# A change to a kernel

A Trainium2 kernel in raw Bass. Each change is traced through the code before it is run; then its result is given, and at the end why.

## The inputs

From the reference program:

~~~python
kernel_name = 'mk_lm_tower_d2_tok_ids512_r4_b8dcfc'
~~~

The reference program's inputs, by name, type and shape:

~~~text
x: int32 [2, 1024]
L0_tok_emb_2: float32 [25000, 128]
L0_tok_emb_3: float32 [25000, 128]
L0_tok_emb_4: float32 [25000, 128]
L0_tok_proj_w: float32 [128, 384]
L0_tok_proj_b: float32 [128]
L0_attn_W_Q: float32 [8, 128, 16]
L0_attn_W_K: float32 [8, 128, 16]
L0_attn_W_V: float32 [8, 128, 16]
L0_attn_W_G: float32 [128, 128]
L0_attn_W_O: float32 [128, 128]
L0_attn_gn_weight: float32 [128]
L0_attn_gn_bias: float32 [128]
L0_ffn_Wr: float32 [8, 128]
L0_ffn_br: float32 [8]
L0_ffn_W1: float32 [8, 128, 256]
L0_ffn_b1: float32 [8, 256]
L0_ffn_W2: float32 [8, 256, 128]
L0_ffn_b2: float32 [8, 128]
L1_attn_Wq: float32 [8, 128, 128]
L1_attn_bq: float32 [8, 128]
L1_attn_Wk: float32 [8, 128, 128]
L1_attn_bk: float32 [8, 128]
L1_attn_Wv: float32 [8, 128, 128]
L1_attn_bv: float32 [8, 128]
L1_attn_Wo: float32 [1024, 128]
L1_ffn_gamma_norm: float32 [128]
L1_ffn_Wq_w: float32 [128, 16384]
L1_ffn_Wq_b: float32 [16384]
L1_ffn_Wkv_w: float32 [128, 2048]
L1_ffn_Wkv_b: float32 [2048]
L1_ffn_aw1_w: float32 [1024, 100]
L1_ffn_aw1_b: float32 [100]
L1_ffn_aw2_w: float32 [100, 100]
L1_ffn_aw2_b: float32 [100]
L1_ffn_wz_g1: float32 [16384]
L1_ffn_wz_w1: float32 [16384, 256]
L1_ffn_wz_b1: float32 [256]
L1_ffn_wz_g2: float32 [256]
L1_ffn_wz_w2: float32 [256, 128]
L1_ffn_wz_b2: float32 [128]
~~~

## The kernel

This version passes the check below. Parts that the changes do not touch are left out, as marked.

~~~python
from contextlib import ExitStack
import numpy as np
import concourse.bass as bass
from concourse import mybir
F32 = mybir.dt.float32
F32R = mybir.dt.float32r
PARTS = ((0, 0), (0, 1), (1, 0))
BF16 = mybir.dt.bfloat16
I32 = mybir.dt.int32
U32 = mybir.dt.uint32
ALU = mybir.AluOpType
ACT = mybir.ActivationFunctionType
AX = mybir.AxisListType
P = 128
B, S, D = 2, 1024, 128
NT = B * S // P
TB = S // P
BANK = 512
H = 8
DH = D // H
VOCAB = 25000
# ... lines 22 to 29 stand in the diff
DMA_SEMS = ("_in", "_loaded", "gathered", "stored")
GAMMAS = (1.0 - np.exp(np.linspace(np.log(1.0 / 32), np.log(1.0 / 128), H))).astype(np.float32)
class Chain:
    def __init__(self, eng, sem, base=0):
        self.eng, self.sem, self.base, self.n = eng, sem, base, 0
# ... lines 35 to 41 left out
class Core:
    def __init__(self, nc, ctx, tag):
        self.nc, self.ctx, self.tag, self.sems, self.primed = nc, ctx, tag, [], []
    def sb(self, name, shape, dt=F32):
        return self.ctx.enter_context(self.nc.sbuf_tensor(f"{self.tag}_{name}", shape, dt))
    def ps(self, name, shape):
        return self.ctx.enter_context(self.nc.psum_tensor(f"{self.tag}_{name}", shape, F32))
    def sem(self, name):
        if not self.sems:
            self.ctx.callback(self.clear)
        self.sems.append(self.nc.alloc_semaphore(f"{self.tag}_{name}"))
        if not name.rstrip("0123456789").endswith(DMA_SEMS):
            self.primed.append(self.sems[-1])
        return self.sems[-1]
    def start(self):
        engines = (self.nc.sync, self.nc.gpsimd, self.nc.vector, self.nc.tensor, self.nc.scalar)
        for n, sem in enumerate(self.primed):
# ... lines 59 to 64 left out
    def __init__(self, core, h, ident, xT, psT, l2=False, xr=None, room=None, lift=None):
        self.nc, self.h, self.ident, self.xT, self.psT, self.l2 = core.nc, h, ident, xT, psT, l2
        self.xr, self.lift = xr, lift
# ... lines 68 to 76 left out
        self.root = core.sem("norm_root")
        self.centred = core.sem("norm_centred")
        self.scaled = core.sem("norm_scaled")
        self.turned = core.sem("norm_turned")
# ... lines 81 to 85 left out
        tot, mean, var, root, inv, norm = (self.stat[:, i, :] for i in range(6))
# ... lines 87 to 130 left out
        var, root, norm = self.stat[:, 2, :], self.stat[:, 3, :], self.stat[:, 5, :]
# ... lines 132 to 136 left out
        nc.scalar.activation(root, var, ACT.Sqrt, bias=self.eps[:], scale=1.0 / D).then_inc(self.root, 1)
# ... lines 138 to 171 left out
        rows = m.sb("rows", [P, NT, 3, D])
        rowsM = m.sb("rowsM", [P, 2, 3, D])
        rowsT = m.sb("rowsT", [P, 2, 3, D])
        ps_t = m.ps("ps_t", [P, 2, BANK])
        ps_h = m.ps("ps_h", [P, 2, BANK])
# ... lines 177 to 179 left out
        masked, turned, rows_ready, projected, h_ready = (
            m.sem(n) for n in ("masked", "turned", "rows_ready", "projected", "h_ready"))
# ... lines 182 to 265 left out
    h, ident, xT = keep["h"], keep["ident"], keep["xT"]
    U = B * H
    K = U * TB
# ... lines 269 to 276 left out
        norm = Norm(m, h, ident, xT, psT, room=[room[:, i * NT * D:(i + 1) * NT * D].rearrange("p (t d) -> p t d", t=NT) for i in range(2)])
# ... lines 278 to 283 left out
        xpos, full = (shared[:, i].rearrange("p (a s) -> p a s", a=a) for i, a in ((0, 2), (1, 4)))
# ... lines 285 to 289 left out
        gate = m.sb("gate", [P, NT, D])
# ... lines 291 to 294 left out
        heads = xT[:, 0:S]
# ... lines 296 to 482 left out
            def exponentials(k):
                n, b, hh, i = unit(k)
                e.wait_ge(s["turned"], START + max(0, 2 * (k - 3)))
                e.wait_ge(s["max_ready"], START + k + 1)
                e.activation(probs[:, k % 4], psS[:, k % 2].rearrange("p a b -> p (a b)"), ACT.Exp, bias=negmax[:, i:i + 1],
                             accum_out=totals[:, b, hh, i:i + 1]).then_inc(s["exped"], 1)
# ... lines 489 to 599 left out
def experts(nc, io, keep):
    h, ident, xT = keep["h"], keep["ident"], keep["xT"]
    with ExitStack() as ctx:
        m = Core(nc, ctx, "moe")
        ps_t = m.ps("ps_t", [P, 2, BANK])
        ps_hid = m.ps("ps_hid", [P, 2, 2, BANK])
        ps_out = m.ps("ps_out", [P, 2, 4, D])
        xr = m.sb("xr", [P, 2, B * S], F32R)
        norm = Norm(m, h, ident, xT, ps_t, xr=xr)
# ... lines 609 to 701 left out
        def _(e):
# ... lines 703 to 734 left out
            with e.Fori(0, NC) as q:
                for x in range(E):
                    e.wait_ge(out_ready, START + q * E + (x + 1))
                    e.wait_ge(out_added, START + q * E + x)
                    for j in range(4):
                        hv = h[:, bass.ds(q * 4 + j, 1), :].rearrange("p a d -> p (a d)")
                        add = e.scalar_tensor_tensor(hv, ps_out[:, x % 2, j, :],
# ... lines 742 to 745 left out
    h, ident, xT = keep["h"], keep["ident"], keep["xT"]
    U = B * H
    K = U * TB
# ... lines 749 to 757 left out
        xr = m.sb("xr", [P, 2, NT * P], F32R)
        norm = Norm(m, h, ident, xT, psT, xr=xr, lift=1.0,
                    room=[room[:, i * NT * D:(i + 1) * NT * D].rearrange("p (t d) -> p t d", t=NT) for i in range(2)])
        probsT = m.sb("probsT", [P, 2, TB, S], F32R)
        wqT, wkT, wvT, wo = (m.sb(n, [P, H, D]) for n in ("wqT", "wkT", "wvT", "wo"))
        bq, bk, bv = (m.sb(n, [P, H]) for n in ("bq", "bk", "bv"))
# ... lines 764 to 774 left out
        total = m.sb("total", [P, TB])
# ... lines 776 to 933 left out
            def exponentials(k):
                if k >= 4:
                    e.wait_ge(s["turned"], START + 2 * (k - 3))
                e.wait_ge(s["max_ready"], START + k + 1)
                e.activation(probs[:, k % 4], psS[:, k % 2].rearrange("p a b -> p (a b)"), ACT.Exp, bias=negmax[:, k % TB:k % TB + 1],
                             accum_out=total[:, k % TB:k % TB + 1]).then_inc(s["exped"], 1)
# ... lines 940 to 1039 left out
                for b, c in adds_out(step):
                    add_out(b, c)
# ... lines 1042 to 1048 stand in the diff
        ps_h = m.ps("ps_h", [P, 2, 2, BANK])
        ps_s = m.ps("ps_s", [P, 2, BANK])
        ps_t = m.ps("ps_t", [P, BANK])
        ps_z = m.ps("ps_z", [P, BANK])
        gamma = m.sb("gamma", [P, 1])
        gamma_row = m.sb("gamma_row", [P, P])
        norm = Norm(m, h, ident, xT, ps_s, l2=True)
        xn = norm.xc
        kcT = m.sb("kcT", [P, B * G, L])
        vcT = m.sb("vcT", [P, B * G, L])
        vc = m.sb("vc", [L, 2, B * G, D], F32R)
        xr = m.sb("xr", [P, 2, NT * P], F32R)
        g1 = m.sb("g1", [P, NQ, QH])
        bq = m.sb("bq", [P, NQ, QH])
# ... lines 1063 to 1069 left out
        wq_in = m.sb("wq_in", [P, 2, QH, P])
        w1_in = m.sb("w1_in", [P, 2, QH, FF2])
        wq_loaded = [m.sem(f"wq_loaded{i}") for i in range(2)]
        w1_loaded = [m.sem(f"w1_loaded{i}") for i in range(2)]
        with ExitStack() as early:
# ... lines 1075 to 1112 left out
            def _(e):
                e.dma_start(gamma[:], io["gamma"]).then_inc(gamma_in, 16)
                for dst, src in ((wkT, "WkT"), (aw1, "aw1"), (bk, "bk"), (aw1_b, "aw1_b"), (aw2, "aw2"), (aw2_b, "aw2_b")):
                    e.dma_start(dst[:], io[src]).then_inc(early_in, 16)
                e.dma_start(bq[:], io["bq"]).then_inc(bq_in, 16)
                for dst, src in ((wkv, "Wkv"), (bv_cols, "bv_cols"), (g1, "g1"), (w2, "w2"), (g2, "g2")):
                    e.dma_start(dst[:], io[src]).then_inc(late_in, 16)
                e.dma_start(bv_row[:], io["bv_row"].partition_broadcast(L)).then_inc(late_in, 16)
# ... lines 1121 to 1128 stand in the diff
                nc.gpsimd.memset(ones[:], 1.0).then_inc(pool_ready, 1)
                c.mark(nc.gpsimd.memset(mean_col[:], 1.0 / (G * GH * D)))
                e.wait_ge(bq_in, 16)
                c.mark(nc.gpsimd.tensor_scalar(bq[:], bq[:], 1.0 / D, None, ALU.mult))
                for ch in range(CH):
                    e.wait_ge(norm.xT_ready, START + ch + 1)
# ... lines 1135 to 1240 left out
            def _(e):
# ... lines 1242 to 1256 left out
                def shift(ch):
                    src = spare[ch][:, 0:4 * L].rearrange("p (t l) -> p t l", t=4)
                    e.wait_ge(w_turned, START + ch + 1)
                    c.then(e.tensor_reduce(tk[:, 0, tiles(ch)], src, AX.X, ALU.max))
                    e.tensor_tensor(w_tok[:, tiles(ch)], src, tk[:, 0, tiles(ch)].unsqueeze(2).to_broadcast([P, 4, L]),
                                    ALU.subtract).then_inc(shifted, 1)
# ... lines 1263 to 1266 left out
                def combine(ch):
# ... lines 1268 to 1272 left out
                    for i in range(4):
                        t = 4 * ch + i
                        last = e.scalar_tensor_tensor(w_tok[:, t, :], w_tok[:, t, :], tk[:, 1, t:t + 1], bank(ch)[:, i * L:(i + 1) * L],
# ... lines 1276 to 1314 left out
                for b in range(B):
                    e.wait_ge(v_high, START + b + 1)
                    e.tensor_tensor(vc[:, 1, b * G:(b + 1) * G].rearrange("l g d -> l (g d)"), vc_full[:, b],
                                    vc[:, 0, b * G:(b + 1) * G].rearrange("l g d -> l (g d)").bitcast(F32), ALU.subtract)
# ... lines 1319 to 1336 stand in the diff
            spread = m2.sb("spread", [P, 4, P])
            hT = m2.sb("hT", [P, 2, 2, BANK])
            th = m2.sb("th", [P, 2, BANK])
            pre = m2.sb("pre", [P, 4, D])
# ... lines 1341 to 1361 stand in the diff
            STEPS = 4
# ... lines 1363 to 1369 stand in the diff
            def rooting(n, stage):
                done = []
                for i, (b, c) in enumerate(units):
                    per = 1 if b == 0 else 2 if (c, stage) == (0, "root") else STEPS
                    first = per * (n - when(b, c, stage))
# ... lines 1375 to 1403 stand in the diff
                store(3)
                e.wait_ge(stored, 16 * len(units))
            @block.gpsimd
            def _(e):
                def scale_wq(q):
                    e.wait_ge(wq_loaded[q % 2], 16 * (q // 2 + 1))
                    e.wait_ge(s["wk_made"], START + q)
                    nc.gpsimd.tensor_tensor(wq[:], wq_in[:, q % 2], gamma_row[:].unsqueeze(1).to_broadcast([P, QH, P]),
                                            ALU.mult).then_inc(s["wq_scaled"], 1)
                def centre_wq(q):
                    e.wait_ge(s["wq_mean"], START + q + 1)
# ... lines 1415 to 1436 stand in the diff
                        nc.gpsimd.tensor_tensor(dst, dst, zsq[:, n % 2], ALU.add).then_inc(s["zz_added"], 1)
                def spread_norm(i):
                    e.wait_ge(s["norm_inverted"], START + i + 1)
                    e.wait_ge(s["wide_ready"], START + i)
                    nc.gpsimd.tensor_tensor(spread[:], ident[:].unsqueeze(1).to_broadcast([P, 4, P]),
                                            inv[:, 0].unsqueeze(2).to_broadcast([P, 4, P]), ALU.mult).then_inc(s["spread_ready"], 1)
# ... lines 1443 to 1484 stand in the diff
                    e.wait_ge(s["wq_summed"], START + q + 1)
                    e.scalar_tensor_tensor(wq_sum[:, 1], wq_sum[:, 0], -1.0 / D, bq[:, q % NQ, :],
# ... lines 1487 to 1497 stand in the diff
                    if step == 0:
# ... lines 1499 to 1524 left out
                def scale_h(i, half, bank):
# ... lines 1526 to 1530 left out
                    for f in range(2):
                        last = e.tensor_scalar(hT[:, half, f], hT[:, half, f], b1[:, f:f + 1], None, ALU.add)
                    last.then_inc(s["h_biased"], 1)
                def gate(i, half):
                    e.wait_ge(s["th_ready"], START + i + 1)
                    e.scalar_tensor_tensor(hT[:, half], th[:], 1.0, hT[:, half], ALU.add, ALU.mult).then_inc(s["h1_ready"], 1)
                def project(i, bank):
# ... lines 1538 to 1540 left out
                    for t in range(4):
                        last = e.scalar_tensor_tensor(pre[:, t], bank[:, t * D:(t + 1) * D], inv[:, 1, t:t + 1], b2[:], ALU.mult, ALU.add)
                    last.then_inc(s["pre_ready"], 1)
                def finish(i, b, half):
# ... lines 1545 to 1548 left out
                    e.scalar_tensor_tensor(res[:, half], pre[:], 0.5, h[:, b * TB + 4 * half:b * TB + 4 * half + 4], ALU.mult, ALU.add
                                           ).then_inc(s["res_out"], 1)
# ... lines 1551 to 1563 stand in the diff
                    for i, b, half in due(n, "power"):
                        if b == 0:
                            keep_power(i, side(n, b, half))
                    for i, b, half in due(n, "scale"):
                        if b == 0:
# ... lines 1569 to 1580 stand in the diff
                        if b == 1:
# ... lines 1582 to 1595 left out
                        finish(i, b, half)
# ... lines 1597 to 1609 stand in the diff
                        e.wait_ge(s["zz_added"], START + n - 1)
                    e.activation(zsq[:, n % 2], ps_z[:], ACT.Square).then_inc(s["squared"], 1)
# ... lines 1612 to 1624 stand in the diff
                        e.copy(hT[:, half, f], ps_h[:, f, half, :]).then_inc(s["h_kept"], 1)
                def tanh(i, half):
                    e.wait_ge(s["h_biased"], START + i + 1)
                    e.wait_ge(s["power_made"], START + i)
                    e.activation(th[:], hT[:, half], ACT.Tanh, scale=0.5).then_inc(s["th_ready"], 1)
                def square_h1(i, half):
                    e.wait_ge(s["h1_ready"], START + i + 1)
                    e.activation(th[:], hT[:, half], ACT.Square, scale=FF2 ** -0.5).then_inc(s["h1_squared"], 1)
                def tanh_out(i):
                    e.wait_ge(s["pre_ready"], START + i + 1)
# ... lines 1635 to 1651 stand in the diff
                        tanh(i, half)
                    for i, b, half in due(n, "square"):
                        square_h1(i, half)
                    for i, b, half in due(n, "out_tanh"):
                        tanh_out(i)
# ... lines 1657 to 1666 stand in the diff
                        for i, b, c in due(n, "wide"):
                            e.wait_ge(s["h_scaled"], START + i + 1)
                        for i, b, c in due(n, "power"):
                            e.wait_ge(s["power_kept"], START + i + 1)
# ... lines 1671 to 1712 stand in the diff
                            e.wait_ge(s["attT_ready"], START + n + 1)
# ... lines 1714 to 1730 stand in the diff
                def widen(i, bank):
                    e.wait_ge(s["spread_ready"], START + i + 1)
                    e.matmul(bank, ones[:], spread[:].rearrange("p t m -> p (t m)"), start=True, stop=True).then_inc(s["wide_ready"], 1)
                def power(i, bank):
# ... lines 1735 to 1739 left out
                def result(i, c, bank):
# ... lines 1741 to 1746 left out
                def tail(n):
# ... lines 1748 to 1753 left out
                    for i, b, c in due(n, "result"):
                        if b == 1:
                            e.wait_ge(s["attT_ready"], START + K)
                            e.wait_ge(s["squared"], START + K)
# ... lines 1758 to 1777 stand in the diff
                    if 0 <= n + 1 < K:
# ... lines 1779 to 1786 stand in the diff
    with ExitStack() as ctx:
        sb = lambda name, shape: ctx.enter_context(nc.sbuf_tensor(name, shape, F32))
# ... lines 1789 to 1791 left out
def layout(inputs):
# ... lines 1793 to 1799 left out
    for n, (first, last) in enumerate(((1, 0), (1, 1), (2, 1))):
# ... lines 1801 to 1823 left out
    power = base[:, None] ** (pos[None, :] / 128.0)
# ... lines 1825 to 1827 left out
    for name, scale in (("xpos_q", power), ("xpos_k", 1.0 / power)):
# ... lines 1829 to 1842 left out
    a["aw1"] = f["L1_ffn_aw1_w"].reshape(G, D, L).transpose(1, 0, 2)
# ... lines 1844 to 1853 stand in the diff
    return {k: np.ascontiguousarray(v) for k, v in a.items()}
# ... lines 1855 to 1859 left out
    io = {name: nc.dram_tensor(f"in_{name}", a.shape, mybir.dt.from_np(a.dtype), kind="ExternalInput").ap()
          for name, a in arrays.items()}
# ... lines 1862 to 1865 left out
~~~

## The check

Each version is built for the chip and then run in the instruction-level simulator with its race detector on. The run must end, and the outputs must be finite and agree with the reference within bounds. A version can fail by a data race, a semaphore race, a deadlock, NaN or inf, wrong values, a read of memory that it has not written, or a refusal by the build. The simulator fills memory that was never written with NaN and refuses most reads of bytes that still belong to an earlier tile. The race detector takes semaphore waits and drains, with what follows from them, as order. Queue order serves between TensorE's matmuls and transposes, except in the row-tile case below; on another engine it does not order a compute instruction's write after an earlier compute instruction's read, whatever the distance. It also counts as data races, when nothing orders them, two engines on one PSUM bank and 32-partition quadrant, reads included; two matmuls from different row tiles of one tiling mode into one bank and quadrant; and two Pool instructions in which different Q7 cores both read or both write the same 16 partitions, the cores being counted from each operand's start partition. A wait on an engine's compute instruction covers its earlier compute instructions. Most reads of SBUF or PSUM bytes last written under another tensor's name are refused, padding included.

## Change 1, to the kernel above

~~~diff
--- before.py
+++ after.py
@@ -22,8 +22,10 @@
 E, FH = 8, 256
 G, GH = 8, 16
 L = 100
-QH = 4
-NQ = G * GH // QH
+QH = 5
+NQ = -(-G * GH // QH)
+PART = L // (QH - 1)
+ROWS = L + PART
 FF2 = 2 * D
 START = 1
 SCORE_PARTS = ((0, 0), (0, 1), (1, 0), (1, 1), (0, 2), (2, 0), (1, 2), (2, 1))
@@ -1042,7 +1044,7 @@
 def latent(nc, io, keep):
     h, ident, xT = keep["h"], keep["ident"], keep["xT"]
     HL = QH * L
-    NS = NQ * TB
+    NS = 2 * G * GH
     CH = 4
     with ExitStack() as ctx:
         m = Core(nc, ctx, "lat")
@@ -1121,8 +1123,8 @@
                 e.dma_start(gamma_row[:], io["gamma_row"].partition_broadcast(P)).then_inc(late_in, 16)
                 e.dma_start(b1[:], io["wz_b1"]).then_inc(late_in, 16)
                 e.dma_start(b2[:], io["wz_b2"].partition_broadcast(P)).then_inc(late_in, 16)
-                e.dma_start(wq_in[:, 0], io["wq_quads"][0]).then_inc(wq_loaded[0], 16)
-                e.dma_start(w1_in[:, 0], io["w1_quads"][0]).then_inc(w1_loaded[0], 16)
+                e.dma_start(wq_in[:, 0], io["wq_fives"][0]).then_inc(wq_loaded[0], 16)
+                e.dma_start(w1_in[:, 0], io["w1_fives"][0]).then_inc(w1_loaded[0], 16)
             @block.gpsimd
             def _(e):
                 c = Chain(e, pool_chain)
@@ -1319,18 +1321,18 @@
         with ExitStack() as late:
             m2 = Core(nc, late, "latm")
             K = B * NS
-            LEAD = 6
+            LEAD = 7
             SLOTS = 8
             wq = m2.sb("wq", [P, QH, P])
             wq_sum = m2.sb("wq_sum", [P, 2, QH])
             wk = m2.sb("wk", [P, 2, 2, HL], F32R)
-            share = m2.sb("share", [L, 2, 2, QH * FF2], F32R)
+            share = m2.sb("share", [ROWS, 2, 2, QH * FF2], F32R)
             vcg = m2.sb("vcg", [P, 2, QH, L])
             top = m2.sb("top", [P, 2, QH])
-            tot = m2.sb("tot", [P, 2, QH])
-            sc = m2.sb("sc", [P, 2, HL])
-            att = m2.sb("att", [P, SLOTS, HL])
-            attT = m2.sb("attT", [L, 2, 2, BANK], F32R)
+            tot = m2.sb("tot", [P, 3, QH])
+            sc = m2.sb("sc", [P, 3, HL])
+            att = m2.sb("att", [P, SLOTS, QH * ROWS])
+            attT = m2.sb("attT", [ROWS, 2, 2, BANK], F32R)
             sums = m2.sb("sums", [P, 2, 4])
             inv = m2.sb("inv", [P, 2, 4])
             newton = m2.sb("newton", [P, 4])
@@ -1341,21 +1343,46 @@
             tx = m2.sb("tx", [P, 4, D])
             res = m2.sb("res", [P, 2, 4, D])
             names = ("wk_made wk_high wk_ready wq_scaled wq_summed wq_mean wq_ready vcg_ready share_made share_high share_ready "
-                     "scores_ready topped shifted exped summed inv_ready weighted turned attT_high attT_ready z_ready squared zz_added added "
+                     "scores_ready topped shifted exped summed inv_ready weighted copied turned attT_high attT_ready z_ready squared zz_added added "
                      "h_kept g2_scaled tail_chain norm_made norm_kept norm_inverted spread_ready wide_ready h_scaled h_biased th_ready h1_ready "
                      "h1_squared power_made power_kept power_inverted res_made pre_ready tx_ready res_out").split()
             s = {n: m2.sem(n) for n in names}
             stored = m2.sem("stored")
+            rows_in = [m2.sem(f"rows{i}_in") for i in range(2)]
             m2.start()
             block = late.enter_context(nc.Block())
-            quad = lambda n: n // TB
-            row = lambda q: q // NQ * G + q % NQ // 4
-            makes_wk = lambda n: (n + LEAD) % TB == 5 and 0 <= (n + LEAD) // TB + 1 < B * NQ
-            makes_share = lambda n: n % TB in (4, 5) and 0 <= n // TB + 1 < B * NQ
+            FIVES = B * NQ
+            heads_of = lambda q: min(QH, G * GH - q % NQ * QH)
+            full = lambda q: heads_of(q) == QH
+            group = lambda q, j: q // NQ * G + (q % NQ * QH + j) // GH
+            runs = lambda q: [(j, max(i for i in range(heads_of(q)) if group(q, i) == group(q, j)) + 1) for j in range(heads_of(q))
+                              if j == 0 or group(q, j) != group(q, j - 1)]
+            pieces = lambda q: [(3, 5), (0, 2), (2, 3)] if full(q) else [(0, 2), (2, 3)]
+            steps = [(q, c, j) for q in range(FIVES) for c in range(2) for j in range(heads_of(q))]
+            first_step = lambda q, c: steps.index((q, c, 0))
+            begins = [first_step(q, 0) for q in range(FIVES)] + [K]
+            adds = lambda n: sum(1 for q, c, j in steps[:n] if j < QH - 1)
+            KT = FIVES * TB
+            tile_of = lambda k: (k // TB, k % TB // 4, k % 4)
+            scored_at = []
+            for k in range(KT):
+                q, c, i = tile_of(k)
+                behind = q > 0 and not full(q - 1 if c == 0 else q)
+                scored_at.append(first_step(q, c) - ((5, 5, 4, 3) if behind else (7, 5, 4, 3))[i])
+            scored = lambda n: [k for k in range(KT) if scored_at[k] == n]
+            last_scored = lambda n: max(k for k in range(KT) if scored_at[k] <= n)
+            finished = lambda n: [k - 1 for k in scored(n) if k > 0] + [KT - 1] * (n == scored_at[KT - 1] + 1)
+            wk_at = {begins[q - 1] - 1: q for q in range(1, FIVES)}
+            share_at = {(begins[q - 1] + heads_of(q - 1) - 1 if q else 2 - LEAD) + i: (q, i) for q in range(FIVES) for i in range(len(pieces(q)))}
+            wq_at = {(begins[q - 1] - 6 if q > 1 else 1 - LEAD): q for q in range(1, FIVES)}
+            vc_at = {begins[q - 1] + 1: q for q in range(1, FIVES)}
+            width = lambda n: ROWS if full(steps[n][0]) and steps[n][2] < QH - 1 else L
+            pieces_before = lambda q: sum(len(pieces(i)) for i in range(q))
+            copied_by = lambda k: sum(1 for i in range(k) if full(i // TB))
             units = [(b, c) for b in range(B) for c in range(2)]
-            MIDDLE = {"norm": 0, "root": 0, "spread": 4, "wide": 8, "scale": 8, "tanh": 9, "gate": 10, "square": 10,
-                      "power": 16, "power_root": 16, "result": 24, "pre": 24, "out_tanh": 24, "out": 25}
-            ENDING = ({"norm": 509, "root": 509, "spread": 510, "wide": 511, "scale": 511, "tanh": 511, "gate": 512, "square": 512,
+            MIDDLE = {"norm": 0, "root": 0, "spread": 4, "wide": 10, "scale": 10, "tanh": 11, "gate": 12, "square": 12,
+                      "power": 20, "power_root": 20, "result": 30, "pre": 30, "out_tanh": 30, "out": 31}
+            ENDING = ({"norm": 510, "root": 510, "spread": 511, "wide": 512, "scale": 512, "tanh": 512, "gate": 512, "square": 512,
                        "power": 513, "power_root": 513, "result": 513, "pre": 514, "out_tanh": 514, "out": 514},
                       {"norm": 512, "root": 512, "spread": 512, "wide": 513, "scale": 513, "tanh": 513, "gate": 513, "square": 513,
                        "power": 514, "power_root": 514, "result": 514, "pre": 515, "out_tanh": 515, "out": 516})
@@ -1363,7 +1390,7 @@
             END = K + 8
             def when(b, c, stage):
                 if b == 0:
-                    return NS + TB + 4 * TB * c + MIDDLE[stage]
+                    return NS + 2 * QH + 8 * QH * c + MIDDLE[stage]
                 return ENDING[c][stage]
             def due(n, stage):
                 return [(i, b, c) for i, (b, c) in enumerate(units) if when(b, c, stage) == n]
@@ -1375,29 +1402,41 @@
                     done += [(i, step) for step in range(first, first + per) if 0 <= first < STEPS]
                 return done
             def spare_bank(n):
-                return ps_s[:, (n + LEAD + 1) % 2]
+                return ps_s[:, (last_scored(n) + 1) % 2]
             def side(n, b, c):
                 return spare_bank(n) if b == 0 else ps_s[:, c]
             def result_bank(n, b, c):
                 return spare_bank(n) if b == 0 else (ps_t, ps_z)[c][:]
+            half_done = lambda b, c: b * NS + NS - 3 + 3 * c
             def kept_in(n):
-                return [c for b, c in units if n == b * NS + NS - 4 + 4 * c]
+                return [c for b, c in units if n == half_done(b, c)]
             @block.sync
             def _(e):
                 def load(q):
                     u = q % 2
                     if q >= 2:
                         e.wait_ge(s["wq_scaled"], START + q - 1)
-                        e.wait_ge(s["share_made"], START + 2 * (q - 1))
-                    e.dma_start(wq_in[:, u], io["wq_quads"][q % NQ]).then_inc(wq_loaded[u], 16)
-                    e.dma_start(w1_in[:, u], io["w1_quads"][q % NQ]).then_inc(w1_loaded[u], 16)
+                        e.wait_ge(s["share_made"], START + pieces_before(q - 1))
+                    e.dma_start(wq_in[:, u], io["wq_fives"][q % NQ]).then_inc(wq_loaded[u], 16)
+                    e.dma_start(w1_in[:, u], io["w1_fives"][q % NQ]).then_inc(w1_loaded[u], 16)
+                def move_rows(q):
+                    u = q % 2
+                    e.wait_ge(s["share_ready"], START + pieces_before(q) + 1)
+                    for j in range(QH - 1):
+                        e.dma_start(share[L:ROWS, u, :, j * FF2:(j + 1) * FF2].bitcast(F32),
+                                    share[j * PART:(j + 1) * PART, u, :, (QH - 1) * FF2:QH * FF2].bitcast(F32)
+                                    ).then_inc(rows_in[u], 16)
                 def store(i):
                     b, c = units[i]
                     e.wait_ge(s["res_out"], START + i + 1)
                     e.dma_start(io["out"][b, c * BANK:(c + 1) * BANK, :].rearrange("(t p) d -> p t d", p=P), res[:, c]).then_inc(stored, 16)
-                for q in range(1, B * NQ):
-                    load(q)
-                    if q == 48:
+                load(1)
+                for q in range(FIVES):
+                    if full(q):
+                        move_rows(q)
+                    if q + 2 < FIVES:
+                        load(q + 2)
+                    if q == 40:
                         store(0)
                         store(1)
                 store(2)
@@ -1415,22 +1454,25 @@
                     nc.gpsimd.tensor_tensor(wq[:], wq[:], wq_sum[:, 1].unsqueeze(2).to_broadcast([P, QH, P]),
                                             ALU.add).then_inc(s["wq_ready"], 1)
                 def scale_vc(q):
-                    e.wait_ge(s["share_made"], START + max(0, 2 * (q - 1)))
-                    nc.gpsimd.tensor_tensor(vcg[:, q % 2], vcT[:, row(q):row(q) + 1, :].to_broadcast([P, QH, L]),
-                                            g1[:, q % NQ, :].unsqueeze(2).to_broadcast([P, QH, L]), ALU.mult).then_inc(s["vcg_ready"], 1)
+                    e.wait_ge(s["share_made"], START + pieces_before(max(0, q - 1)))
+                    for j, end in runs(q):
+                        g = group(q, j)
+                        last = nc.gpsimd.tensor_tensor(vcg[:, q % 2, j:end], vcT[:, g:g + 1, :].to_broadcast([P, end - j, L]),
+                                                       g1[:, q % NQ, j:end].unsqueeze(2).to_broadcast([P, end - j, L]), ALU.mult)
+                    last.then_inc(s["vcg_ready"], 1)
                 def weight(k):
-                    u = k % 2
+                    q, u, n = k // TB, k % 3, heads_of(k // TB)
                     e.wait_ge(s["inv_ready"], START + k + 1)
                     if k >= SLOTS:
-                        e.wait_ge(s["turned"], START + 4 * (k // 4 - 1))
+                        e.wait_ge(s["turned"], START + first_step(*tile_of(k - 4)[:2]))
                     nc.gpsimd.tensor_tensor(
-                        att[:, k % SLOTS].rearrange("p (j l) -> p j l", j=QH), sc[:, u].rearrange("p (j l) -> p j l", j=QH),
-                        tot[:, u].unsqueeze(2).to_broadcast([P, QH, L]), ALU.mult).then_inc(s["weighted"], 1)
+                        att[:, k % SLOTS].rearrange("p (j l) -> p j l", j=QH)[:, 0:n, 0:L], sc[:, u, 0:n * L].rearrange("p (j l) -> p j l", j=n),
+                        tot[:, u, 0:n].unsqueeze(2).to_broadcast([P, n, L]), ALU.mult).then_inc(s["weighted"], 1)
                 def add_squares(n):
-                    b, c = n // NS, n % TB // 4
+                    b, c = n // NS, steps[n][1]
                     dst = zz[:, b, c * BANK:(c + 1) * BANK]
                     e.wait_ge(s["squared"], START + n + 1)
-                    if n % NS in (0, 4):
+                    if n % NS in (0, QH):
                         nc.gpsimd.tensor_copy(dst, zsq[:, n % 2]).then_inc(s["zz_added"], 1)
                     else:
                         e.wait_ge(s["zz_added"], START + n)
@@ -1443,42 +1485,44 @@
                 scale_wq(0)
                 centre_wq(0)
                 for n in range(-LEAD, END):
-                    k = n + LEAD
-                    if 1 <= k <= K:
-                        weight(k - 1)
+                    for k in finished(n):
+                        weight(k)
                     if 1 <= n <= K:
                         add_squares(n - 1)
-                    if n % TB == 1 and 0 <= quad(n) + 1 < B * NQ:
-                        scale_vc(quad(n) + 1)
                     if n == -LEAD:
                         scale_vc(0)
-                    if k % TB == 0 and quad(k) + 1 < B * NQ:
-                        scale_wq(quad(k) + 1)
-                    if k % TB == 3 and quad(k) + 1 < B * NQ:
-                        centre_wq(quad(k) + 1)
+                    if n in vc_at:
+                        scale_vc(vc_at[n])
+                    if n in wq_at:
+                        scale_wq(wq_at[n])
+                    if n - 2 in wq_at:
+                        centre_wq(wq_at[n - 2])
                     for i, b, c in due(n, "spread"):
                         spread_norm(i)
             @block.vector
             def _(e):
                 c = Chain(e, s["tail_chain"])
                 def shift(k):
-                    src = ps_s[:, k % 2, 0:HL].rearrange("p (j l) -> p j l", j=QH)
+                    n = heads_of(k // TB)
+                    src = ps_s[:, k % 2, 0:n * L].rearrange("p (j l) -> p j l", j=n)
                     e.wait_ge(s["scores_ready"], START + k + 1)
-                    e.tensor_reduce(top[:, k % 2], src, AX.X, ALU.max).then_inc(s["topped"], 1)
+                    e.tensor_reduce(top[:, k % 2, 0:n], src, AX.X, ALU.max).then_inc(s["topped"], 1)
                     e.wait_ge(s["topped"], START + k + 1)
-                    if k >= 2:
-                        e.wait_ge(s["weighted"], START + k - 1)
-                    e.tensor_tensor(sc[:, k % 2].rearrange("p (j l) -> p j l", j=QH), src,
-                                    top[:, k % 2].unsqueeze(2).to_broadcast([P, QH, L]), ALU.subtract).then_inc(s["shifted"], 1)
+                    if k >= 3:
+                        e.wait_ge(s["weighted"], START + k - 2)
+                        e.wait_ge(s["copied"], START + copied_by(k - 2))
+                    e.tensor_tensor(sc[:, k % 3, 0:n * L].rearrange("p (j l) -> p j l", j=n), src,
+                                    top[:, k % 2, 0:n].unsqueeze(2).to_broadcast([P, n, L]), ALU.subtract).then_inc(s["shifted"], 1)
                 def total(k):
-                    u = k % 2
+                    u, n = k % 3, heads_of(k // TB)
                     e.wait_ge(s["exped"], START + k + 1)
-                    e.tensor_reduce(tot[:, u], sc[:, u].rearrange("p (j l) -> p j l", j=QH), AX.X, ALU.add).then_inc(s["summed"], 1)
+                    e.tensor_reduce(tot[:, u, 0:n], sc[:, u, 0:n * L].rearrange("p (j l) -> p j l", j=n), AX.X, ALU.add).then_inc(s["summed"], 1)
                     e.wait_ge(s["summed"], START + k + 1)
-                    e.reciprocal(tot[:, u], tot[:, u]).then_inc(s["inv_ready"], 1)
+                    e.reciprocal(tot[:, u, 0:n], tot[:, u, 0:n]).then_inc(s["inv_ready"], 1)
                 def low(n):
+                    w = width(n)
                     e.wait_ge(s["attT_high"], START + n + 1)
-                    e.tensor_tensor(attT[:, n % 2, 1], ps_t[0:L, :], attT[:, n % 2, 0].bitcast(F32), ALU.subtract).then_inc(s["attT_ready"], 1)
+                    e.tensor_tensor(attT[0:w, n % 2, 1], ps_t[0:w, :], attT[0:w, n % 2, 0].bitcast(F32), ALU.subtract).then_inc(s["attT_ready"], 1)
                 def mean_wq(q):
                     e.wait_ge(s["wq_scaled"], START + q + 1)
                     e.tensor_reduce(wq_sum[:, 0], wq[:], AX.X, ALU.add).then_inc(s["wq_summed"], 1)
@@ -1487,11 +1531,13 @@
                                            ALU.mult, ALU.add).then_inc(s["wq_mean"], 1)
                 def low_wk(q, bank):
                     e.wait_ge(s["wk_high"], START + q + 1)
-                    e.tensor_tensor(wk[:, q % 2, 1], bank[:, 0:HL], wk[:, q % 2, 0].bitcast(F32), ALU.subtract).then_inc(s["wk_ready"], 1)
-                def low_share(q, half, bank):
-                    cols = slice(half * BANK, (half + 1) * BANK)
-                    e.wait_ge(s["share_high"], START + 2 * q + half + 1)
-                    e.tensor_tensor(share[:, q % 2, 1, cols], bank[0:L, :], share[:, q % 2, 0, cols].bitcast(F32),
+                    cols = slice(0, heads_of(q) * L)
+                    e.tensor_tensor(wk[:, q % 2, 1, cols], bank[:, cols], wk[:, q % 2, 0, cols].bitcast(F32), ALU.subtract).then_inc(s["wk_ready"], 1)
+                def low_share(q, i, bank):
+                    j, end = pieces(q)[i]
+                    cols = slice(j * FF2, end * FF2)
+                    e.wait_ge(s["share_high"], START + pieces_before(q) + i + 1)
+                    e.tensor_tensor(share[0:L, q % 2, 1, cols], bank[0:L, 0:(end - j) * FF2], share[0:L, q % 2, 0, cols].bitcast(F32),
                                     ALU.subtract).then_inc(s["share_ready"], 1)
                 def inverse_root(which, step, floor, done):
                     x, y = sums[:, which], inv[:, which]
@@ -1551,13 +1597,15 @@
                 mean_wq(0)
                 low_wk(0, ps_s[:, 1])
                 for n in range(-LEAD, END):
-                    k = n + LEAD
-                    if k < K:
+                    for k in scored(n)[:-1]:
                         shift(k)
-                    if makes_wk(n):
-                        low_wk(quad(k) + 1, spare_bank(n))
-                    if makes_share(n):
-                        low_share(quad(n) + 1, n % TB - 4, spare_bank(n))
+                        total(k - 1)
+                    for k in scored(n)[-1:]:
+                        shift(k)
+                    if n in wk_at:
+                        low_wk(wk_at[n], spare_bank(n))
+                    if n in share_at:
+                        low_share(*share_at[n], spare_bank(n))
                     for i, b, half in due(n, "norm"):
                         if b == 0:
                             keep_norm(i, side(n, b, half))
@@ -1569,12 +1617,12 @@
                             scale_h(i, half, side(n, b, half))
                     for i, b, half in due(n, "pre"):
                         project(i, result_bank(n, b, half))
-                    if 1 <= k <= K:
-                        total(k - 1)
+                    for k in finished(n)[-1:]:
+                        total(k)
                     if 0 <= n + 1 < K:
                         low(n + 1)
-                    if k % TB == 2 and quad(k) + 1 < B * NQ:
-                        mean_wq(quad(k) + 1)
+                    if n - 1 in wq_at:
+                        mean_wq(wq_at[n - 1])
                     if n == -LEAD:
                         e.tensor_tensor(w2[:], w2[:], g2[:].unsqueeze(2).to_broadcast([P, 2, D]), ALU.mult).then_inc(s["g2_scaled"], 1)
                     for i, b, half in due(n, "norm"):
@@ -1597,13 +1645,24 @@
             @block.scalar
             def _(e):
                 def exponentials(k):
+                    cols = slice(0, heads_of(k // TB) * L)
                     e.wait_ge(s["shifted"], START + k + 1)
-                    e.activation(sc[:, k % 2], sc[:, k % 2], ACT.Exp).then_inc(s["exped"], 1)
+                    e.activation(sc[:, k % 3, cols], sc[:, k % 3, cols], ACT.Exp).then_inc(s["exped"], 1)
+                def copy_last(k):
+                    if not full(k // TB):
+                        return
+                    e.wait_ge(s["inv_ready"], START + k + 1)
+                    if k >= SLOTS:
+                        e.wait_ge(s["turned"], START + first_step(*tile_of(k - 4)[:2]))
+                    e.activation(att[:, k % SLOTS].rearrange("p (j l) -> p j l", j=QH)[:, 0:QH - 1, L:ROWS],
+                                 sc[:, k % 3, (QH - 1) * L:HL].rearrange("p (j l) -> p j l", j=QH - 1),
+                                 ACT.Copy, scale=tot[:, k % 3, QH - 1:QH]).then_inc(s["copied"], 1)
                 def high(n):
+                    w = width(n)
                     e.wait_ge(s["turned"], START + n + 1)
                     if n >= 2:
                         e.wait_ge(s["z_ready"], START + n - 1)
-                    e.copy(attT[:, n % 2, 0], ps_t[0:L, :]).then_inc(s["attT_high"], 1)
+                    e.copy(attT[0:w, n % 2, 0], ps_t[0:w, :]).then_inc(s["attT_high"], 1)
                 def square(n):
                     e.wait_ge(s["z_ready"], START + n + 1)
                     if n >= 2:
@@ -1612,13 +1671,16 @@
                 def high_wk(q, bank):
                     e.wait_ge(s["wk_made"], START + q + 1)
                     e.wait_ge(s["scores_ready"], START + max(0, TB * (q - 1)))
-                    e.copy(wk[:, q % 2, 0], bank[:, 0:HL]).then_inc(s["wk_high"], 1)
-                def high_share(q, half, bank):
-                    e.wait_ge(s["share_made"], START + 2 * q + half + 1)
-                    e.wait_ge(s["added"], START + max(0, TB * (q - 1)))
-                    e.copy(share[:, q % 2, 0, half * BANK:(half + 1) * BANK], bank[0:L, :]).then_inc(s["share_high"], 1)
+                    cols = slice(0, heads_of(q) * L)
+                    e.copy(wk[:, q % 2, 0, cols], bank[:, cols]).then_inc(s["wk_high"], 1)
+                def high_share(q, i, bank):
+                    j, end = pieces(q)[i]
+                    e.wait_ge(s["share_made"], START + pieces_before(q) + i + 1)
+                    if q >= 2:
+                        e.wait_ge(s["added"], START + adds(begins[q - 1]))
+                    e.copy(share[0:L, q % 2, 0, j * FF2:end * FF2], bank[0:L, 0:(end - j) * FF2]).then_inc(s["share_high"], 1)
                 def keep_h(n, half):
-                    e.wait_ge(s["added"], START + n)
+                    e.wait_ge(s["added"], START + adds(n))
                     if n > NS + 4:
                         e.wait_ge(s["res_made"], START + half + 1)
                     for f in range(2):
@@ -1635,17 +1697,21 @@
                     e.activation(tx[:], pre[:], ACT.Tanh, scale=0.5).then_inc(s["tx_ready"], 1)
                 high_wk(0, ps_s[:, 1])
                 for n in range(-LEAD, END):
-                    k = n + LEAD
-                    if makes_wk(n):
-                        high_wk(quad(k) + 1, spare_bank(n))
-                    if makes_share(n):
-                        high_share(quad(n) + 1, n % TB - 4, spare_bank(n))
+                    if n in wk_at:
+                        high_wk(wk_at[n], spare_bank(n))
+                    if n in share_at:
+                        high_share(*share_at[n], spare_bank(n))
                     if 0 <= n + 1 < K:
                         high(n + 1)
-                    if k < K:
+                    for k in scored(n)[:-1]:
+                        exponentials(k)
+                        copy_last(k - 1)
+                    for k in scored(n)[-1:]:
                         exponentials(k)
                     if 0 <= n < K:
                         square(n)
+                    for k in finished(n)[-1:]:
+                        copy_last(k)
                     for half in kept_in(n):
                         keep_h(n, half)
                     for i, b, half in due(n, "tanh"):
@@ -1657,10 +1723,11 @@
             @block.tensor
             def _(e):
                 def free_spare(n):
-                    if makes_wk(n):
-                        e.wait_ge(s["wk_ready"], START + quad(n + LEAD) + 2)
-                    if makes_share(n):
-                        e.wait_ge(s["share_ready"], START + 2 * (quad(n) + 1) + n % TB - 4 + 1)
+                    if n in wk_at:
+                        e.wait_ge(s["wk_ready"], START + wk_at[n] + 1)
+                    if n in share_at:
+                        q, i = share_at[n]
+                        e.wait_ge(s["share_ready"], START + pieces_before(q) + i + 1)
                     if n < NS + NS // 2:
                         for i, b, c in due(n, "norm"):
                             e.wait_ge(s["norm_kept"], START + i + 1)
@@ -1671,42 +1738,50 @@
                         for i, b, c in due(n, "result"):
                             e.wait_ge(s["pre_ready"], START + i + 1)
                 def score(k):
-                    tile = k // NS * TB + k % TB
+                    q, c, i = tile_of(k)
+                    tile, cols = q // NQ * TB + 4 * c + i, slice(0, heads_of(q) * L)
                     if k % TB == 0:
-                        e.wait_ge(s["wk_ready"], START + quad(k) + 1)
+                        e.wait_ge(s["wk_ready"], START + q + 1)
                     if k >= 2:
                         e.wait_ge(s["shifted"], START + k - 1)
                     for i, (x_part, w_part) in enumerate(PARTS):
-                        mm = e.matmul(ps_s[:, k % 2, 0:HL], xr[:, x_part, tile * P:(tile + 1) * P], wk[:, quad(k) % 2, w_part],
+                        mm = e.matmul(ps_s[:, k % 2, cols], xr[:, x_part, tile * P:(tile + 1) * P], wk[:, q % 2, w_part, cols],
                                       start=(i == 0), stop=(i == 2))
                     mm.then_inc(s["scores_ready"], 1)
                 def make_wk(q, bank):
                     e.wait_ge(s["wq_ready"], START + q + 1)
-                    for j in range(QH):
-                        mm = e.matmul(bank[:, j * L:(j + 1) * L], wq[:, j, :], kcT[:, row(q), :], start=True, stop=True)
+                    for j in range(heads_of(q)):
+                        mm = e.matmul(bank[:, j * L:(j + 1) * L], wq[:, j, :], kcT[:, group(q, j), :], start=True, stop=True)
                     mm.then_inc(s["wk_made"], 1)
-                def make_share(q, half, bank):
-                    if half == 0:
+                def make_share(q, i, bank):
+                    first, end = pieces(q)[i]
+                    if i == 0:
                         e.wait_ge(w1_loaded[q % 2], 16 * (q // 2 + 1))
                         e.wait_ge(s["vcg_ready"], START + q + 1)
-                    for j in range(2):
-                        mm = e.matmul(bank[0:L, j * FF2:(j + 1) * FF2], vcg[:, q % 2, 2 * half + j, :], w1_in[:, q % 2, 2 * half + j, :],
+                    for j in range(first, end):
+                        mm = e.matmul(bank[0:L, (j - first) * FF2:(j - first + 1) * FF2], vcg[:, q % 2, j, :], w1_in[:, q % 2, j, :],
                                       start=True, stop=True)
                     mm.then_inc(s["share_made"], 1)
                 def turn(n):
-                    half, j = n % TB // 4, n % 4
+                    q, c, j = steps[n]
+                    w, k = width(n), q * TB + 4 * c
                     if j == 0:
-                        e.wait_ge(s["weighted"], START + n + 4)
+                        e.wait_ge(s["weighted"], START + k + 4)
+                        e.wait_ge(s["copied"], START + copied_by(k + 4))
                     e.wait_ge(s["attT_ready"], START + n)
                     for i in range(4):
-                        mm = e.transpose(ps_t[0:L, i * P:(i + 1) * P], att[:, (n - j + i) % SLOTS, j * L:(j + 1) * L], ident[:])
+                        mm = e.transpose(ps_t[0:w, i * P:(i + 1) * P], att[:, (k + i) % SLOTS, j * ROWS:j * ROWS + w], ident[:])
                     mm.then_inc(s["turned"], 1)
                 def add(n):
-                    q, half, j = quad(n), n % TB // 4, n % 4
-                    if n % TB == 0:
-                        e.wait_ge(s["share_ready"], START + 2 * q + 2)
-                    if n % NS in (0, 4) and n >= NS:
-                        e.wait_ge(s["h_kept"], START + 2 * half + 2)
+                    (q, c, j), w = steps[n], width(n)
+                    if full(q) and j == QH - 1:
+                        return
+                    if (c, j) == (0, 0):
+                        e.wait_ge(s["share_ready"], START + pieces_before(q + 1))
+                        if full(q):
+                            e.wait_ge(rows_in[q % 2], 16 * (QH - 1) * sum(1 for i in range(q + 1) if full(i) and i % 2 == q % 2))
+                    if n % NS in (0, QH) and n >= NS:
+                        e.wait_ge(s["h_kept"], START + 2 * c + 2)
                     e.wait_ge(s["attT_high"], START + n + 1)
                     for a_part, w_parts in ((0, (0, 1)), (1, (0,))):
                         if a_part == 1:
@@ -1714,17 +1789,19 @@
                         for f in range(2):
                             for w_part in w_parts:
                                 cols = slice(j * FF2 + f * P, j * FF2 + (f + 1) * P)
-                                mm = e.matmul(ps_h[:, f, half, :], share[:, q % 2, w_part, cols], attT[:, n % 2, a_part],
-                                              start=(n % NS in (0, 4) and (a_part, w_part) == (0, 0)),
-                                              stop=(n % NS in (NS - 5, NS - 1) and a_part == 1), skip_group_check=True)
+                                mm = e.matmul(ps_h[:, f, c, :], share[0:w, q % 2, w_part, cols], attT[0:w, n % 2, a_part],
+                                              start=(n % NS in (0, QH) and (a_part, w_part) == (0, 0)),
+                                              stop=(n % NS in (NS - 4, NS - 1) and a_part == 1), skip_group_check=True)
                     mm.then_inc(s["added"], 1)
                 def reduce_heads(n):
+                    q, c, j = steps[n]
                     e.wait_ge(s["squared"], START + n)
+                    e.wait_ge(s["attT_ready"], START + n + 1)
                     for i, (v_part, a_part) in enumerate(PARTS):
-                        mm = e.matmul(ps_z[:], vc[:, v_part, row(quad(n))], attT[:, n % 2, a_part], start=(i == 0), stop=(i == 2))
+                        mm = e.matmul(ps_z[:], vc[:, v_part, group(q, j)], attT[0:L, n % 2, a_part], start=(i == 0), stop=(i == 2))
                     mm.then_inc(s["z_ready"], 1)
                 def norm_z(i, b, c, bank):
-                    e.wait_ge(s["zz_added"], START + b * NS + NS - 4 + 4 * c)
+                    e.wait_ge(s["zz_added"], START + half_done(b, c))
                     for t in range(4):
                         mm = e.matmul(bank[:, t:t + 1], zz[:, b, c * BANK + t * P:c * BANK + (t + 1) * P], mean_col[:], start=True, stop=True)
                     mm.then_inc(s["norm_made"], 1)
@@ -1758,20 +1835,19 @@
                         result(i, c, result_bank(n, b, c))
                 make_wk(0, ps_s[:, 1])
                 for n in range(-LEAD, END):
-                    k = n + LEAD
                     if n - 1 >= -LEAD:
                         free_spare(n - 1)
-                    if k < K:
+                    for k in scored(n):
                         score(k)
-                    if makes_wk(n):
-                        e.wait_ge(s["shifted"], START + k)
-                        make_wk(quad(k) + 1, spare_bank(n))
-                    if makes_share(n):
-                        e.wait_ge(s["shifted"], START + k)
-                        make_share(quad(n) + 1, n % TB - 4, spare_bank(n))
-                    if n < K - LEAD:
+                    if n in wk_at or n in share_at:
+                        e.wait_ge(s["shifted"], START + last_scored(n))
+                    if n in wk_at:
+                        make_wk(wk_at[n], spare_bank(n))
+                    if n in share_at:
+                        make_share(*share_at[n], spare_bank(n))
+                    if n <= scored_at[KT - 1]:
                         if any(due(n, stage) for stage in ("norm", "wide", "power", "result")):
-                            e.wait_ge(s["shifted"], START + k)
+                            e.wait_ge(s["shifted"], START + last_scored(n))
                         tail(n)
                     if 0 <= n < K:
                         add(n)
@@ -1779,8 +1855,8 @@
                         turn(n + 1)
                     if 0 <= n < K:
                         reduce_heads(n)
-                    if n >= K - LEAD:
-                        e.wait_ge(s["shifted"], START + K)
+                    if n > scored_at[KT - 1]:
+                        e.wait_ge(s["shifted"], START + KT)
                         tail(n)
 PHASES = [embed, retention, experts, attention, latent]
 def build(nc, io, phases=PHASES):
@@ -1844,10 +1920,13 @@
     a["bk"], a["bv_cols"] = f["L1_ffn_Wkv_b"].reshape(2, G, D).transpose(0, 2, 1)
     a["bv_row"] = f["L1_ffn_Wkv_b"][G * D:]
     a["aw1_b"], a["aw2"], a["aw2_b"] = f["L1_ffn_aw1_b"].reshape(L, 1), f["L1_ffn_aw2_w"], f["L1_ffn_aw2_b"].reshape(L, 1)
-    per_quad = lambda v: v.reshape(NQ, QH, D).transpose(2, 0, 1)
-    a["g1"], a["bq"] = per_quad(f["L1_ffn_wz_g1"]), per_quad(f["L1_ffn_Wq_b"])
-    a["wq_quads"] = f["L1_ffn_Wq_w"].T.reshape(NQ, QH, D, D).transpose(0, 2, 1, 3)
-    a["w1_quads"] = f["L1_ffn_wz_w1"].reshape(NQ, QH, D, FF2).transpose(0, 2, 1, 3)
+    def fives(v):
+        heads = np.zeros((NQ * QH,) + v.shape[1:], v.dtype)
+        heads[:G * GH] = v
+        return heads.reshape((NQ, QH) + v.shape[1:])
+    a["g1"], a["bq"] = (fives(f[name].reshape(G * GH, D)).transpose(2, 0, 1) for name in ("L1_ffn_wz_g1", "L1_ffn_Wq_b"))
+    a["wq_fives"] = fives(f["L1_ffn_Wq_w"].T.reshape(G * GH, D, D)).transpose(0, 2, 1, 3)
+    a["w1_fives"] = fives(f["L1_ffn_wz_w1"].reshape(G * GH, D, FF2)).transpose(0, 2, 1, 3)
     a["wz_b1"], a["wz_b2"] = f["L1_ffn_wz_b1"].reshape(2, P).T, f["L1_ffn_wz_b2"]
     a["w2"] = f["L1_ffn_wz_w2"].reshape(2, P, D).transpose(1, 0, 2)
     a["g2"] = f["L1_ffn_wz_g2"].reshape(2, P).T
~~~

### Trace

1. Hunks in order.
 - Constants: QH 5, NQ 26, PART 25, ROWS 125, so HL = 500. NS = 256, K = 512, LEAD = 7.
 - Inputs `wq_fives`, `w1_fives` are padded to 130 heads.
 - `share` and `attT` grow to 125 partitions, `att` to 8×625 columns, `sc`/`tot` to three slots. Semaphores `copied` and `rows_in[2]` are new.
 - Schedule tables replace `quad`, `row`, `makes_wk`, `makes_share`. The stage tables MIDDLE and ENDING move.
 - Sync gains `move_rows`; Pool's `scale_vc`, `weight`, `add_squares` are reindexed.
 - Vector `shift`/`total`/`low*`, Scalar `copy_last`/`high*`, and TensorE `score`/`turn`/`add`/`reduce_heads` follow. `layout` pads with zeros.

2. Step counts. 25 full fives give 10 steps each and the last (3 heads) gives 6, which is 256 = NS. FIVES = 52, KT = 416. `begins` runs 0, 10, ..., 250, 256, 266, ..., 506, 512. Array shapes: `fives` gives (26,5,...), so g1/bq become (128,26,5) and wq (26,128,5,128), matching `wq_in[:, u]`. The padded heads are finite zeros.

3. Math of the fifth head. `copy_last` puts head 4's keys 25j..25j+24 in columns 100..124 of chunk j. `move_rows` puts `share[25j:25j+25]`, chunk 4, in rows 100..124 of chunk j. The contraction over 125 rows therefore adds head 4, and `add` returns at j = 4. `reduce_heads` still needs head 4 by itself; `weight` writes `[:, 0:n, 0:L]` with n = 5, and `turn` at j = 4 reads columns 500..599. The values agree. For the 3-head five, `width` is 100 and only chunks 0..2 are read.

4. PSUM groups. `start` fires at n%256 in (0, 5), the first steps of c = 0 and c = 1. `stop` fires at 252 and 255, the last of each half (250..252, 253..255). `half_done` gives 253 and 256. `keep_h` waits `adds(n)`, which counts only steps that issue an add. `add(256)` waits h_kept START+2, supplied at Scalar's iteration 253; `add(261)` waits START+4, supplied at 256. Banks: ps_h 4, ps_s 2, ps_t 1, ps_z 1, total 8. Bank widths are 500 columns for scores and 512 at most for a piece.

5. Score schedule. First tiles fall at -7,-5,-4,-3,-2,0,1,2, then 3,5,6,7,8,10,11,12. Around the short five, tiles 200..203 are at 243,245,246,247; 204 and 205 at 248; 206 at 249; 207 at 250; 208 and 209 at 251; 210 at 252; 211 at 253. The end has 412 and 413 at 504 and 415 at 506. Order is monotone.

6. Spare bank collisions? wk falls at -1, 9, ..., 239, 249, 255, 265; share at -5..-3, 4..6, ..., 244, 245, 252..254, 260..262, 270..272. The middle stages use 266, 276, 286, 296 and 306, 316, 326, 336, so nothing shares an iteration. At n = 4 the last tile is 8, the spare is bank 1, and `shifted` START+8 covers tile 7. Score 9 at n = 5 enters that bank after `free_spare(4)` waits share_ready. At -5, score(1) writes bank 1 after wk_ready and the spare is bank 0 after shift(0). Two engines therefore never share these banks unordered.

7. Three-slot `sc`. shift(k) waits weighted START+k-2 and `copied_by(k - 2)`, that is, tiles up to k-3, exactly the slot's last readers. `tot` is rewritten later on Vector behind the same waits. `top[k%2]`: its read in shift(k) is closed by total(k), which waits exped after shifted, before shift(k+2). In the double iteration 248 the order is shift(204), total(203), shift(205), total(204), so this still holds.

8. `att` reuse. weight(k) and copy_last(k) wait turned up to the start of tile k-4's group, so all turns of tile k-8's group are over. copy_last's columns 100..124 are disjoint from weight's 0..99. Its `sc` and `tot` inputs are ordered by inv_ready, which follows exped. `turn` waits both weighted and copied START+copied_by(k+4) at j = 0.

9. Deadlock at the short five? weight(204) in iteration 248 needs turn(249), issued by TensorE in 248 after score(204) and score(205), neither of which needs weight(204). weight(208) in 251 needs turn(252), also in 251; that turn needs low(251) from Vector's iteration 250. Scalar's high(252) then proceeds, exp(208) and total(208) follow, and copy_last(208) comes after square(251), whose reduce follows turn(252). shift(209) needs weight(206), which is earlier. make_share(26,0) at 252 needs scale_vc(26), behind weight(208) on Pool; no edge returns. At 504, weight(412) needs turn(505), again in 504. No cycle.

10. `share` and row DMAs. Piece order is (3,5) first, so share_ready +1 covers chunk 4, high and low. high_share(q) waits `adds(begins[q - 1])`, the end of q-2's adds, and those adds had waited rows_in, so both source and destination rows are free. rows_in rises 64 per full five of that parity; the next four DMAs start only after the previous wait. By the Trainium skill's DMA page only the full count means landed, and the wait asks for the full count. The name ends in `_in`, so it is unprimed, matching the wait without START.

11. Loads and weights. load(q) waits wq_scaled q-1 and share_made through q-2. load(2) is free after iteration -3 and is used at 4. load(27) waits share 25 (245) and is used at 250. scale_wq(27) at 250 needs make_wk(26) at 249. wk slot reuse waits 8(q-1) scores. vcg's reuse waits pieces of q-2; its run instructions write disjoint columns from one start partition.

12. attT. high(n) waits z_ready of n-2, which follows its add. `reduce_heads` gained attT_ready because `add` can return early. ps_z waits squared. add_squares copies at 0 and 5 and adds elsewhere with zz_added.

13. Ending. Norm c0 at 510 waits zz_added 509, produced by Pool's iteration 509. Root takes 510 and 511, spread 511, wide 512; tanh, gate and square also 512. Norm c1 at 512 waits count 512, from Pool's iteration 512 before spread. The bodies of `scale_h` and `keep_norm` are left out; printed dependencies run forward.

14. Space. Growth is about 20 KB per partition (att 7200, share 4096, sc 2800, w1_in 2048, wk 1600, others). The total cannot be formed from the printed lines, though listed buffers come to roughly 190 KB of about 208 KiB. New operands are legal: compute starts at partition 0, only the DMA starts at 100, and Pool touches no PSUM.

15. Forecast. No fault is found. The riskiest access is the DMA into rows 100..124 of `share`, closed by `rows_in` before `add` and by `added` before the rewrite. The residual risk is SBUF space and hidden ending lines. The version is expected to pass.

Verdict before the run: it passes the check (chance of passing: 80 in 100).

### Result

The version passed the check. It also gave the right result on a Trainium2 chip.

## Why change 1 passed

A near version deadlocked:

~~~text
DeadlockException: Deadlock detected!
simulate(): machine quiescent with 6 timeline(s) still parked — deadlock:
  Core 0: DVE waits for PE, PE waits for DVE.
  The program has branches, so an instruction said to be still to come may never run.
  Core 0: DVE is stuck at I-23509 (TensorReduce, kernel.py:1509): latm_scores_ready (Sem125) is 416 and must be >= 417. PE I-40950 (Matmult, kernel.py:1748) would add 1, but comes 3 instructions after I-40947, where PE is stuck.
[cut]
~~~

From that version to this one:

~~~diff
--- before.py
+++ after.py
@@ -1846,5 +1846,5 @@
                     if n in share_at:
                         make_share(*share_at[n], spare_bank(n))
-                    if n < K - LEAD:
+                    if n <= scored_at[KT - 1]:
                         if any(due(n, stage) for stage in ("norm", "wide", "power", "result")):
                             e.wait_ge(s["shifted"], START + last_scored(n))
@@ -1856,5 +1856,5 @@
                     if 0 <= n < K:
                         reduce_heads(n)
-                    if n >= K - LEAD:
+                    if n > scored_at[KT - 1]:
                         e.wait_ge(s["shifted"], START + KT)
                         tail(n)
~~~

The place most easily broken is the handover on TensorE from scoring to the ending. The last tile is 415 (q 51, c 1, i 3). `first_step` is 509, and the short five gives the lead `(5, 5, 4, 3)`, so `scored_at[KT - 1]` is 509 − 3 = 506. The full wait `e.wait_ge(s["shifted"], START + KT)` asks for 417. Under `if n > scored_at[KT - 1]:` it first stands in iteration 507, after `score(415)` has been issued.

The near version keeps `if n >= K - LEAD:`, that is, 505. Iteration 505 has issued only `score(414)`, so `shifted` can reach 416 at most. TensorE waits for 417 with `score(415)` still behind it. Vector's `shift(415)` waits for `scores_ready` START + 416 = 417, which matches the message: value 416, a Matmult on PE that would add 1, three instructions after the stuck one. That I-40947 carries the `shifted` wait is likely, since the message does not name its semaphore.

In the kernel before the change, tiles were scored while `k < K` with `k = n + LEAD`, so the last score came at `K - LEAD - 1` and the old gate was exact. The deciding rule comes from code and message: an engine's later instruction cannot meet a wait that holds the same engine.

The trace in hindsight. The forecast was right. Steps 5 and 9 came nearest: step 5 places "415 at 506", which recounts as 509 − 3, and step 9 closes the slot-reuse cycles at the short five and at 504. Neither compares 506 with K − LEAD = 505 or quotes the two gates around `tail(n)`, so "No cycle" was reached without testing the riskiest wait. Step 15 chose the row DMAs instead; their `rows_in` and `added` waits do close that risk.

Step 13 rested partly on left-out bodies, and step 14's total of "roughly 190 KB" was an estimate. The pass settles the doubts over space and hidden ending lines in the simulator; the right result on the chip settles the value there.

To carry over. When a change replaces a uniform lead by a table of issue times, compute the last entry and compare it with every gate that still uses the old constant. A wait for the full count must stand after the last instruction on that engine which the count depends on.
